# A change to a kernel

A Trainium2 kernel in raw Bass. Each change is traced through the code before it is run; then its result is given, and at the end why.

## The inputs

From the reference program:

~~~python
kernel_name = 'mk_gps_d1_gnn_r32_90b7ad'
~~~

The reference program's inputs, by name, type and shape:

~~~text
x: float32 [3125, 256]
src: int32 [50000]
dst: int32 [50000]
L0_gnn_W1: float32 [256, 512]
L0_gnn_b1: float32 [512]
L0_gnn_g1: float32 [512]
L0_gnn_bt1: float32 [512]
L0_gnn_W2: float32 [512, 256]
L0_gnn_b2: float32 [256]
L0_gnn_g2: float32 [256]
L0_gnn_bt2: float32 [256]
L0_gnn_eps_gin: float32 []
L0_mix_Wq: float32 [4, 256, 256]
L0_mix_Wk: float32 [4, 256, 256]
L0_mix_Wv: float32 [4, 256, 256]
L0_mix_Wo: float32 [4, 256, 256]
L0_mix_bo: float32 [4, 256]
L0_mix_ln1_g: float32 [4, 256]
L0_mix_ln1_b: float32 [4, 256]
L0_mix_W1: float32 [4, 256, 1024]
L0_mix_b1: float32 [4, 1024]
L0_mix_W2: float32 [4, 1024, 256]
L0_mix_b2: float32 [4, 256]
L0_mix_ln2_g: float32 [4, 256]
L0_mix_ln2_b: float32 [4, 256]
L0_ffn_router_w: float32 [8, 256]
L0_ffn_w1: float32 [8, 256, 256]
L0_ffn_b1: float32 [8, 256]
L0_ffn_w2: float32 [8, 256, 256]
L0_ffn_b2: float32 [8, 256]
~~~

## The kernel

This version passes the check below. Parts that the changes do not touch are left out, as marked.

~~~python
from contextlib import ExitStack
import concourse.bass as bass
from concourse import mybir
F32 = mybir.dt.float32
F16 = mybir.dt.float16
I32 = mybir.dt.int32
U32 = mybir.dt.uint32
ALU = mybir.AluOpType
ACT = mybir.ActivationFunctionType
AX = mybir.AxisListType.X
ds = bass.ds
N, D, L, E = 3125, 256, 4, 8
P = 128
TT = 125
TG = 5
GT = TT * TG
NG = N // GT
NT = N // TT
KC = D // P
FF = 4 * D
FC = FF // P
HEADS, DH = 8, 32
SCALE = DH ** -0.25
# ... lines 24 to 31 left out
GF = 2 * D
GC = GF // P
W_UP = 64.0
K_UP = 256.0
C_DOWN = 1.0 / (W_UP * K_UP)
PARTS = ((0, 375), (375, 250))
# ... lines 38 to 43 left out
def build(nc, a, stop=""):
    ctx = ExitStack()
    with ctx:
        def sb(name, shape, dt):
            return ctx.enter_context(nc.sbuf_tensor(name, shape, dt))
        def sem(name):
            return ctx.enter_context(nc.semaphore(name))
        X = sb("X", [TT, NT * D], F32)
        Z = sb("Z", [TT, (NT + 1) * D], F32)
        ft32 = sb("FT", [P, KC * N], F32)[:, :]
        FT = ft32.bitcast(F16).rearrange("p (s c n) -> p s c n", s=2, c=KC)
        KV = sb("KV", [P, 12800], F32)
        WAs = sb("WAs", [P, 2, WA], F16)
        wb32 = sb("WBs", [P, WB], F32)[:, :]
        hid32 = sb("HID", [P, FC * GT], F32)[:, :]
        WBs = wb32.bitcast(F16).rearrange("p (s n) -> p s n", s=2)
        HID = hid32.bitcast(F16).rearrange("p (s c n) -> p s c n", s=2, c=FC)
        H1 = sb("H1", [TT, TG, D], F32)
        QS = sb("QS", [TT, TG, D], F32)
# ... lines 63 to 70 left out
        IDF = sb("IDF", [P, P], F32)
        MASK = sb("MASK", [P, P], F32)
        EPSB = sb("EPSB", [TT, 2], F32)
# ... lines 74 to 80 left out
        KSUM = sb("KSUM", [P, KC, NG], F32)
# ... lines 82 to 84 left out
        CTX = hid32[:, 4000:4000 + KC * P].bitcast(F16).rearrange("p (s c n) -> p s c n", s=2, c=KC)
        M = sb("M", [P, 2, KC, D], F16)
        KR = KV[:, 0:KC * N].rearrange("p (c n) -> p c n", c=KC)
        V = KV[:TT, KC * N:KC * N + NT * D].bitcast(F16).rearrange("p (s n) -> p s n", s=2)
        KE = hid32[:, 0:KC * GT].rearrange("p (c n) -> p c n", c=KC)
        KT = hid32[:TT, KC * GT:KC * GT + 2 * TG * P].bitcast(F16).rearrange(
            "p (s m j c) -> p s m j c", s=2, m=KC, j=TG)
        XIN = QS
# ... lines 93 to 112 left out
        IOTA = sb("IOTA", [P, TT], F16)
        IDXR = sb("IDXR", [P, RING, 4], I32)
        LOC = sb("LOC", [P, RING, 2], F32)
        OH = sb("OH", [P, RING, 2, TT], F16)
        GAT = KV[:, 0:RING * 2 * D].bitcast(F16).rearrange("p (r c n) -> p r c n", r=RING, c=2)
        GPR = sb("GPR", [P, 3 * GC + 3 * KC], F32)
        GW1 = wb32[:, 0:KC * GF]
        TH = KV[:, 0:GC * N].rearrange("p (c n) -> p c n", c=GC)
        ZT = hid32[:, 0:KC * GT].rearrange("p (c n) -> p c n", c=KC)
# ... lines 122 to 124 left out
        BVE = sb("BVE", [P, 4, GC], F32)
        ID64 = sb("ID64", [TT, TT], F16)
        MWC = 8195
        MWS = MWC // NG
        MW = KV[:, 0:MWC].bitcast(F16).rearrange("p (s n) -> p s n", s=2)
        STM = wb32[:, KC * GF:KC * GF + MWS]
        RW = sb("RW", [P, 2, KC * E], F16)
        RWF = wb32[:, 3600:3600 + 2 * KC * E].rearrange("p (s n) -> p s n", s=2)
        EB1 = sb("EB1", [P, E * KC], F32)
# ... lines 134 to 139 left out
        CB = Z[:, 9 * NT * E:10 * NT * E].rearrange("p (t e) -> p t e", e=E)
        CBG = wb32[:TT, 3560:3560 + TG * E]
        CT = wb32[:E, 2670:2670 + GT]
        XHL = QN[:, :, :].bitcast(F16)
        FFP = ctx.enter_context(nc.psum_tensor("FFP", [P, 4, 512], F32))
        PT = ctx.enter_context(nc.psum_tensor("PT", [P, 2, 512], F32))
        TM = ctx.enter_context(nc.psum_tensor("TM", [P, 2, 512], F32))
        KTP = [b.rearrange("p b c -> p (b c)")[:TT, :TG * P].rearrange("p (j c) -> p j c", j=TG)
# ... lines 148 to 162 left out
        UX, U1, U2, U3 = Unit("x"), Unit("1"), Unit("2"), Unit("3")
        names = """list_step bn_step x_loaded x_used xn_hl_hi xn_hl_lo xn_stored z_init consts consts0 prm0_loaded prm_loaded wa_loaded wa_used wa_split wb_loaded wb_used wb_split k_mm k_evac k_max v_hi q_max qv_mm qv_evac q_exp q_sum q_rinv q_norm q_turned q_hi q_lo kmax_all k_bias ke ke_turned kt_hi kt_lo ctx_zero ctx_mm ctx_acc ctx_lo m_mm m_lo ao_mm ao_evac f1_mm g_hi g_lo f2_mm f2_evac eps_ready out_stored xhl_free held dst_loaded cnt cnt_mm g_list list_ready consts1 bias_step oh_loc oh_done agg_mm agg_add gw_loaded zs z_turned zt t_mm t_evac t_stat bn_mv bn_b xhl_loaded xhl_used th_relu th_hi th_lo y_mm y_evac y_stat r_relu r_turned x1 x_in_loaded x_in_used x_plus mw_loaded mw_used mw_split rw_lo x_tok log_mm log rt comb cbg cb_turned ct cb_mm cb_add e1_mm eg_hi eg_lo e2_mm e_out""".split()
        S = {n: sem(n) for n in names}
# ... lines 166 to 168 left out
        def hold(engine, semaphore, value):
            engine.wait_ge(semaphore, value)
            engine.sem_inc(S["held"], 1)
        def xt(t):
            return X[:, ds(t * D, D)]
        def ft(part, k, off, w):
            return FT[:, part, k, ds(off, w)]
        @block.sync
        def _(sp):
# ... lines 178 to 192 left out
            def store_xn(g):
                sp.wait_ge(S["xn_hl_lo"], g + 1)
                sp.dma_start(a["xn_hl"].rearrange("(g j p) d -> g p j d", g=NG, j=TG)[ds(g, 1)]
                             .rearrange("a p j d -> p (a j) d"), XHL).then_inc(S["xn_stored"], 16)
                sp.wait_ge(S["xn_stored"], 16 * g + 16)
                sp.sem_inc(S["xhl_free"], 1)
# ... lines 199 to 213 left out
            with sp.Fori(0, L) as l:
                sp.wait_ge(U1.lo, 15 * l + 13)
# ... lines 216 to 226 left out
                with sp.Fori(0, NG - 1) as g:
                    next_wa(l, g)
                    edges_of(l * NG + g + 1)
                next_wa(l, NG - 1)
            sp.wait_ge(S["f2_evac"], L * NG * TG + 1)
            sp.dma_start(GW1, a["gw1"]).then_inc(S["gw_loaded"], 16)
            sp.dma_start(GPR[:, :], a["gprm"]).then_inc(S["gw_loaded"], 16)
            sp.dma_start(RWF[:, 0, :], a["rw"]).then_inc(S["gw_loaded"], 16)
# ... lines 235 to 247 stand in the diff
                sp.wait_ge(S["e_out"], g * (E * TG) + E * TG + 1)
                sp.dma_start(a["out"].rearrange("(g j p) d -> g p j d", g=NG, j=TG)[ds(g, 1)].rearrange("a p j d -> p (a j) d"),
# ... lines 250 to 261 stand in the diff
            pool.sem_inc(S["wb_used"], 1)
            pool.sem_inc(S["q_norm"], 1)
            pool.sem_inc(S["x_tok"], 1)
            pool.memset(EXPO[:, :], -0.5).then_inc(S["consts0"], 1)
            pool.memset(IDF[:, :], 0.0).then_inc(S["consts0"], 1)
            pool.memset(MASK[:, :], 1.0).then_inc(S["consts0"], 1)
            pool.memset(SELF, W_UP).then_inc(S["consts0"], 1)
            pool.iota(KIDI[:, :], pattern=[[P, 2]], base=0, channel_multiplier=1).then_inc(S["consts0"], 1)
            pool.iota(IOTI, pattern=[[1, TT]], base=0, channel_multiplier=0).then_inc(S["consts0"], 1)
            pool.iota(R8I[:, :], pattern=[[-1, E]], base=E, channel_multiplier=0).then_inc(S["consts0"], 1)
# ... lines 272 to 277 left out
            pool.affine_select(out=SELF, in_=SELF, compare_op=ALU.is_ge, fill=0.0, base=0,
                               pattern=[[-2, L], [0, TT]], channel_multiplier=1).then_inc(S["consts0"], 1)
            pool.wait_ge(S["consts0"], 10)
            pool.affine_select(out=SELF, in_=SELF, compare_op=ALU.is_ge, fill=0.0, base=1,
                               pattern=[[2, L], [0, TT]], channel_multiplier=-1).then_inc(S["consts1"], 1)
            hold(pool, S["consts1"], 1)
# ... lines 284 to 289 left out
            pool.memset(Z[:, NT * D:(NT + 1) * D], 0.0).then_inc(S["consts"], 1)
            pool.memset(ONES, 1.0).then_inc(S["consts"], 1)
            pool.memset(CNT[:, 0:1], 0.0).then_inc(S["consts"], 1)
            pool.memset(CNT[:, NT:NT + 1], float(ER)).then_inc(S["consts"], 1)
            pool.tensor_scalar(ID64[:, :], IDF[:TT, :TT], W_UP, 0.0, ALU.mult, ALU.add).then_inc(S["consts"], 1)
            def rstd(U, u):
                hold(pool, U.moments, (u + 1) * TG)
                pool.tensor_scalar(U.VE[:, :], U.MV[:, :, 1], 1.0, EPS, ALU.mult, ALU.add).then_inc(U.scales, 1)
                pool.wait_ge(U.scales, 3 * u + 1)
                pool.tensor_tensor(U.RS[:, :], U.VE[:, :], EXPO[:TT, 0:TG], ALU.pow).then_inc(U.scales, 1)
                pool.wait_ge(U.scales, 3 * u + 2)
                pool.tensor_tensor(U.MR[:, :], U.MV[:, :, 0], U.RS[:, :], ALU.mult).then_inc(U.scales, 1)
            def split_a(i, g):
                hold(pool, S["wa_split"], 3 * i + 1)
                pool.tensor_scalar(STA[:, :], STA[:, :], W_UP, 0.0, ALU.mult, ALU.add).then_inc(S["wa_split"], 1)
# ... lines 305 to 333 left out
            hold(pool, S["xn_stored"], 16 * NG)
            with pool.Fori(0, L) as l:
                with pool.Fori(0, NG) as g:
                    n = l * NG + g
                    pool.wait_ge(S["q_turned"], n * 3 + 1)
                    for j in range(TG):
                        pool.wait_ge(S["q_rinv"], n * TG + j + 1)
                        pool.tensor_tensor(QN[:, j, :].rearrange("p (h c) -> p h c", h=HEADS),
                                           QS[:, j, :].rearrange("p (h c) -> p h c", h=HEADS),
                                           RINV[:, j, :].unsqueeze(2).to_broadcast([TT, HEADS, DH]), ALU.mult)\
                            .then_inc(S["q_norm"], 1)
                    split_b(n, g)
                hold(pool, S["ke"], (l + 1) * NG * KC)
                gathers(l * NG, range(0, 6))
                rstd(U2, l * NG)
                gathers(l * NG, range(6, RING))
                with pool.Fori(0, NG - 1) as g:
                    n = l * NG + g
                    gathers(n + 1, range(0, 9))
                    rstd(U2, n + 1)
                    gathers(n + 1, range(9, RING))
                    rstd(U1, n + NG)
                    split_a(n + NG, g)
                split_a(l * NG + 2 * NG - 1, NG - 1)
                rstd(U1, l * NG + 2 * NG - 1)
            def bn_scales(i, chunks, g0, b0):
                pool.wait_ge(S["bn_mv"], (GC, GC + KC)[i])
                pool.tensor_scalar(BVE[:, 0, :chunks], BMV[:, :chunks, 1], 1.0, EPS, ALU.mult, ALU.add).then_inc(S["bn_step"], 1)
                pool.wait_ge(S["bn_step"], 4 * i + 1)
                pool.tensor_tensor(BVE[:, 1, :chunks], BVE[:, 0, :chunks], EXPO[:, :chunks], ALU.pow).then_inc(S["bn_step"], 1)
                pool.wait_ge(S["bn_step"], 4 * i + 2)
                pool.tensor_tensor(BVE[:, 2, :chunks], BVE[:, 1, :chunks], GPR[:, g0:g0 + chunks], ALU.mult).then_inc(S["bn_step"], 1)
                pool.wait_ge(S["bn_step"], 4 * i + 3)
                pool.tensor_tensor(BVE[:, 0, :chunks], BVE[:, 2, :chunks], BMV[:, :chunks, 0], ALU.mult).then_inc(S["bn_step"], 1)
                pool.wait_ge(S["bn_step"], 4 * i + 4)
                pool.tensor_tensor(BVE[:, 3, :chunks], GPR[:, b0:b0 + chunks], BVE[:, 0, :chunks], ALU.subtract).then_inc(S["bn_b"], 1)
            pool.wait_ge(S["gw_loaded"], 80)
            pool.tensor_scalar(RWF[:, 1, :], RWF[:, 0, :], W_UP, 0.0, ALU.mult, ALU.add).then_inc(S["rw_lo"], 1)
            pool.wait_ge(S["rw_lo"], 1)
# ... lines 373 to 402 stand in the diff
            pe.sem_inc(S["ke_turned"], 2)
            pe.sem_inc(S["ctx_mm"], 2)
            for c in ("y_mm", "cb_mm"):
                pe.sem_inc(S[c], 1)
            pe.sem_inc(S["r_turned"], 1)
            pe.sem_inc(S["z_turned"], 1)
            pe.sem_inc(S["agg_mm"], RING)
            for U in (U1, U2, U3):
                pe.sem_inc(U.turned, 1)
            def turn(U, u, H, free, pairs=(0, 1, 2)):
                for i in pairs:
# ... lines 414 to 417 left out
                    for t in range(w // TT):
                        for c in range(KC):
                            last = pe.transpose(PT[:, i % 2, c * 250 + t * TT:c * 250 + (t + 1) * TT],
                                                H[:, 2 * i + t, c * P:(c + 1) * P], IDF[:TT, :TT])
                    last.then_inc(U.turned, 1)
            def mm3(out, lhs, rhs, chunks, more=False):
                for k in range(chunks):
                    for s, (x, y) in enumerate(PASSES):
                        last = pe.matmul(out, lhs(x, k), rhs(y, k), start=(k == 0 and s == 0),
                                         stop=(not more and k == chunks - 1 and s == len(PASSES) - 1))
                return last
            pe.wait_ge(S["consts"], 10)
            pe.wait_ge(S["cnt"], NT - 1)
            pe.matmul(TM[:, 0, 0:NT + 1], ONES[:TT], CNT[:, :], start=True, stop=True).then_inc(S["cnt_mm"], 1)
            pe.wait_ge(S["g_list"], 6)
            pe.matmul(TM[:, 1, :], ONES, DIAG.rearrange("p w h n -> p (w h n)"), start=True, stop=True).then_inc(S["cnt_mm"], 1)
            pe.wait_ge(S["list_ready"], 3)
            with pe.Fori(0, NG - 1) as g:
                turn(U1, g, H1, {0: (U1.lo, g * 3 + 1), 2: (U1.lo, g * 3 + 2)})
            def bias(out, l, w):
                return pe.matmul(out, SEL[:, ds(l, 1), :].rearrange("p a c -> p (a c)"), BIAS[:, w * D:(w + 1) * D],
                                 start=False, stop=True)
            def k_product(l, g, n):
                pe.wait_ge(U1.lo, 3 * n + 4)
                pe.wait_ge(S["k_evac"], 4 * n + 1)
                for m in range(KC):
                    for p, (off, w) in enumerate(PARTS):
# ... lines 445 to 453 left out
            def turn_q(n, pairs=(0, 1, 2)):
                for i in pairs:
# ... lines 456 to 459 left out
                    for t in range(w // TT):
                        for c in range(KC):
                            last = pe.transpose(PT[:, i % 2, c * 250 + t * TT:c * 250 + (t + 1) * TT],
# ... lines 463 to 476 left out
            def aggregate(n, u, free):
                pe.wait_ge(S["oh_done"], n * RING + 2 * u + 2)
                pe.wait_ge(*free)
                for h in range(2):
                    r = 2 * u + h
                    pe.wait_ge(gathered[u], 64 * n + 64)
                    for c in range(2):
                        for s in range(2):
                            last = pe.matmul(TM[:TT, u % 2, h * D:(h + 1) * D], OH[:, r, c, :], GAT[:, r, c, s * D:(s + 1) * D],
# ... lines 486 to 528 left out
            with pe.Fori(0, L) as l:
# ... lines 530 to 546 left out
                def turn_k(g, m):
# ... lines 548 to 550 left out
                    for j in range(TG):
                        last = pe.transpose(KTP[m][:, j, :], KE[:, m, j * TT:(j + 1) * TT], IDF[:, :])
                    last.then_inc(S["ke_turned"], 1)
                def context(g, m):
# ... lines 555 to 557 left out
                    for j in range(TG):
                        for s, (x, y) in enumerate(PASSES):
                            last = pe.matmul(TM[:, m, :P], V[:, x, ds(g * (TG * D) + (j * D + m * P), P)],
# ... lines 561 to 575 left out
                for m in range(KC):
                    for s, (x, y) in enumerate(PASSES):
                        last = pe.matmul(FFP[:, 0, m * D:(m + 1) * D], CTX[:, x, m, :],
# ... lines 579 to 592 left out
            with pe.Fori(0, NG) as g:
                for i, (off, w) in enumerate(PAIRS):
                    pe.wait_ge(S["zs"], g + 1)
                    pe.wait_ge(S["zt"], 3 * g + 1 + (1 if i == 2 else 0))
                    for t in range(w // TT):
                        for c in range(KC):
                            last = pe.transpose(PT[:, i % 2, c * 250 + t * TT:c * 250 + (t + 1) * TT],
                                                H1[:, 2 * i + t, c * P:(c + 1) * P], IDF[:TT, :TT])
                    last.then_inc(S["z_turned"], 1)
                pe.wait_ge(S["zt"], 3 * g + 4)
                for m in range(GC):
                    for p, (off, w) in enumerate(PARTS):
                        pe.wait_ge(S["t_evac"], 8 * g + 2 * m + p + 1)
                        for k in range(KC):
                            last = pe.matmul(FFP[:, 2 * (m % 2) + p, :w], GW1[:, k * GF + m * P:k * GF + (m + 1) * P],
                                             ZT[:, k, off:off + w], start=(k == 0), stop=(k == KC - 1))
                        last.then_inc(S["t_mm"], 1)
            pe.wait_ge(S["wa_split"], 3 * (L + 1) * NG)
            with pe.Fori(0, NG) as g:
                pe.wait_ge(S["th_lo"], g * GC + GC)
                pe.wait_ge(S["xhl_loaded"], 16 * g + 16)
                for m in range(KC):
                    for p, (off, w) in enumerate(PARTS):
                        pe.wait_ge(S["y_evac"], 4 * g + 2 * m + p + 1)
                        out = FFP[:, 2 * m + p, :w]
                        for k in range(GC):
                            for s, (x, y) in enumerate(PASSES):
                                pe.matmul(out, WAs[:, x, k * D + m * P:k * D + (m + 1) * P], HID[:, y, k, off:off + w],
                                          start=(k == 0 and s == 0), stop=False, skip_group_check=True)
                        tiles = range(off // TT, (off + w) // TT)
                        for j in tiles:
                            for s in range(2):
                                last = pe.matmul(FFP[:, 2 * m + p, j * TT - off:(j + 1) * TT - off],
                                                 XHL[:, j, s * D + m * P:s * D + (m + 1) * P], ID64[:, :],
                                                 start=False, stop=(j == tiles[-1] and s == 1), skip_group_check=True)
                        last.then_inc(S["y_mm"], 1)
            with pe.Fori(0, NG) as g:
                pe.wait_ge(S["r_relu"], KC * (g + 1))
                for j in range(TG):
                    if j != 1:
                        pe.wait_ge(S["x1"], g * TG + (j if j else 1))
                    for c in range(KC):
                        last = pe.transpose(TM[:TT, j % 2, c * P:(c + 1) * P], ZT[:, c, j * TT:(j + 1) * TT], IDF[:, :])
                    last.then_inc(S["r_turned"], 1)
            pe.wait_ge(S["rw_lo"], 3)
            with pe.Fori(0, NG) as g:
                turn(U3, g, H1, {0: (U3.lo, 3 * g + 1), 2: (U3.lo, 3 * g + 2)})
                pe.wait_ge(U3.lo, 3 * g + 4)
                pe.wait_ge(S["log"], g + 1)
                for j in range(TG):
# ... lines 643 to 680 stand in the diff
            def split_hi(stage, loaded, W, w, split, i, g):
                act.wait_ge(loaded, 16 * i + 16)
                act.activation(W[:, 0, ds(g * w, w)], stage[:, :], ACT.Copy, scale=W_UP).then_inc(split, 1)
            def split_hi_a(i, g):
                split_hi(STA, S["wa_loaded"], WAs, WAS, S["wa_split"], i, g)
            def ln_hi(U, u, g, scale, bias, pairs=(0, 1, 2)):
                for i in pairs:
                    off, w = PAIRS[i]
                    act.wait_ge(U.turned, 3 * u + i + 2)
                    for c in range(KC):
                        ps = PT[:, i % 2, c * 250:c * 250 + w]
                        act.activation(ft(0, c, g * GT + off, w), ps, ACT.Identity,
                                       bias=bias[:, c:c + 1], scale=scale[:, c:c + 1]).then_inc(U.hi, 1)
                        act.activation(ps, ps, ACT.Identity,
                                       bias=bias[:, c:c + 1], scale=scale[:, c:c + 1]).then_inc(U.hi, 1)
            act.wait_ge(S["prm0_loaded"], 48)
            act.activation(EPSB[:, 1:2], EPSB[:, 0:1], ACT.Identity, bias=1.0, scale=1.0).then_inc(S["eps_ready"], 1)
            act.wait_ge(S["eps_ready"], 1)
            def rows_of_xn(g):
                for j in range(TG):
# ... lines 701 to 703 left out
                    act.activation(XHL[:, j, 0:D], xt(g * TG + j), ACT.Copy).then_inc(S["xn_hl_hi"], 1)
                    act.activation(Z[:, ds(g * (TG * D) + j * D, D)], xt(g * TG + j), ACT.Copy,
                                   scale=EPSB[:, 1:2]).then_inc(S["z_init"], 1)
            rows_of_xn(0)
            split_hi_a(0, 0)
            with act.Fori(1, NG) as g:
                rows_of_xn(g)
                split_hi_a(g, g)
                ln_hi(U1, g - 1, g - 1, PR0[:, 0:KC], PR0[:, KC:2 * KC])
            def q_hi(g, n, pairs=(0, 1, 2)):
                for i in pairs:
                    off, w = PAIRS[i]
                    act.wait_ge(S["q_turned"], 3 * n + i + 2)
                    act.activation(FT[:, 0, :, ds(g * GT + off, w)],
                                   PT[:, i % 2, 0:500].rearrange("p (c w) -> p c w", c=KC)[:, :, :w],
                                   ACT.Copy, scale=W_UP).then_inc(S["q_hi"], 1)
            def phase_a(l, g, n, with_q, with_ln=False):
                for m in range(KC):
                    for p, (off, w) in enumerate(PARTS):
# ... lines 723 to 744 left out
            def gelu(n):
                for m in range(FC):
                    for p, (off, w) in enumerate(PARTS):
                        ps = FFP[:, 2 * (m % 2) + p, :w]
                        act.wait_ge(S["f1_mm"], 16 * n + 2 * m + p + 1)
                        act.activation(HID[:, 0, m, off:off + w], ps, ACT.Gelu, bias=PRM[:, 8 + m:9 + m],
                                       scale=1 / W_UP).then_inc(S["g_hi"], 1)
                        act.activation(ps, ps, ACT.Gelu, bias=PRM[:, 8 + m:9 + m],
                                       scale=1 / W_UP).then_inc(S["g_hi"], 1)
            with act.Fori(0, L) as l:
# ... lines 755 to 759 left out
                def k_exp(g, m):
                    act.wait_ge(S["ke_turned"], (l * NG + g) * KC + m + 1)
                    act.activation(KE[:, m, :], KR[:, m, ds(g * GT, GT)], ACT.Exp, bias=NKB[:, m:m + 1],
                                   scale=SCALE / W_UP, accum_out=KSUM[:, m, ds(g, 1)]).then_inc(S["ke"], 1)
# ... lines 764 to 782 left out
                hold(act, S["m_mm"], l + 1)
# ... lines 784 to 787 left out
                with act.Fori(1, NG - 1) as g:
                    n = l * NG + g
                    gelu(n)
                    ln_hi(U1, n + NG - 1, g - 1, PRM[:, 0:2], PRM[:, 2:4])
# ... lines 792 to 794 left out
                ln_hi(U1, n0 + 2 * NG - 2, NG - 2, PRM[:, 0:2], PRM[:, 2:4])
                split_hi_a(n0 + 2 * NG - 1, NG - 1)
            act.sem_inc(S["zt"], 1)
            act.sem_inc(S["t_evac"], 4)
            act.sem_inc(S["y_evac"], 4)
            act.sem_inc(S["ct"], 1)
            act.wait_ge(S["gw_loaded"], 80)
            with act.Fori(0, NG) as g:
                for i, (off, w) in enumerate(PAIRS):
                    act.wait_ge(S["z_turned"], 3 * g + i + 2)
                    act.activation(ZT[:, :, off:off + w],
                                   PT[:, i % 2, 0:500].rearrange("p (c w) -> p c w", c=KC)[:, :, :w],
                                   ACT.Copy).then_inc(S["zt"], 1)
                for m in range(GC):
                    for p, (off, w) in enumerate(PARTS):
                        act.wait_ge(S["t_mm"], 8 * g + 2 * m + p + 1)
                        act.activation(TH[:, m, ds(g * GT + off, w)], FFP[:, 2 * (m % 2) + p, :w], ACT.Identity,
                                       bias=GPR[:, m:m + 1]).then_inc(S["t_evac"], 1)
            act.wait_ge(S["bn_b"], 1)
            with act.Fori(0, NG) as g:
                for m in range(GC):
                    act.activation(TH[:, m, ds(g * GT, GT)], TH[:, m, ds(g * GT, GT)], ACT.Relu,
                                   bias=BVE[:, 3, m:m + 1], scale=BVE[:, 2, m:m + 1]).then_inc(S["th_relu"], 1)
                hold(act, S["y_mm"], 4 * g + 1)
                for m in range(GC):
                    hold(act, S["th_relu"], g * GC + m + 1)
                    act.activation(HID[:, 0, m, :], TH[:, m, ds(g * GT, GT)], ACT.Copy).then_inc(S["th_hi"], 1)
                for m in range(KC):
                    for p, (off, w) in enumerate(PARTS):
                        act.wait_ge(S["y_mm"], 4 * g + 2 * m + p + 2)
# ... lines 825 to 835 stand in the diff
                    act.activation(FT[:, 0, :, ds(g * GT + off, w)],
                                   PT[:, i % 2, 0:500].rearrange("p (c w) -> p c w", c=KC)[:, :, :w],
# ... lines 838 to 860 stand in the diff
                         ("f2_evac", 1), ("g_lo", 1)):
                v.sem_inc(S[s], c)
            v.sem_inc(U1.lo, 1)
            v.sem_inc(U2.lo, 1)
            v.sem_inc(U3.lo, 1)
            v.sem_inc(S["oh_loc"], RING)
            v.sem_inc(S["agg_add"], 1)
            for c in ("x1", "log", "cb_add", "e_out"):
                v.sem_inc(S[c], 1)
            v.sem_inc(S["eg_lo"], 4)
            def stats(U, u, src):
                for j in range(TG):
                    v.bn_stats(U.ST[:, j, :], src(j)).then_inc(U.stats, 1)
                hold(v, U.stats, u * TG + TG)
                for j in range(TG):
                    v.bn_aggr(U.MV[:, j, :], U.ST[:, j, :]).then_inc(U.moments, 1)
            def norm(U, u, src, dst):
                v.wait_ge(U.scales, 3 * u + 3)
                for j in range(TG):
                    v.tensor_scalar(dst(j), src(j), U.RS[:, j:j + 1], U.MR[:, j:j + 1], ALU.mult,
                                    ALU.subtract).then_inc(U.h, 1)
            def ln_lo(U, u, g, pairs=(0, 1, 2)):
                for i in pairs:
                    off, w = PAIRS[i]
                    v.wait_ge(U.hi, 12 * u + 4 * (i + 1))
                    v.tensor_tensor(FT[:, 1, :, ds(g * GT + off, w)],
                                    PT[:, i % 2, 0:500].rearrange("p (c w) -> p c w", c=KC)[:, :, :w],
                                    FT[:, 0, :, ds(g * GT + off, w)], ALU.subtract).then_inc(U.lo, 1)
            tile_of = lambda g: lambda j: X[:, ds(g * (TG * D) + j * D, D)]
            def first_norms(g, before, after):
                norm(UX, g, tile_of(g), tile_of(g))
                if after:
                    hold(v, S["x_loaded"], 16 * g + 32)
                    stats(UX, g + 1, tile_of(g + 1))
                if before:
                    v.wait_ge(U1.turned, 3 * (g - 1) + 1)
                    norm(U1, g - 1, tile_of(g - 1), lambda j: H1[:, j, :])
                hold(v, UX.h, (g + 1) * TG)
                stats(U1, g, tile_of(g))
                for j in range(TG):
                    v.wait_ge(S["xn_hl_hi"], g * TG + j + 1)
                    last = v.tensor_tensor(XHL[:, j, D:2 * D], tile_of(g)(j), XHL[:, j, 0:D], ALU.subtract)
                last.then_inc(S["xn_hl_lo"], 1)
                if before:
                    ln_lo(U1, g - 1, g - 1)
            hold(v, S["x_loaded"], 16)
            stats(UX, 0, tile_of(0))
# ... lines 908 to 911 left out
            for t in range(1, NT):
                v.tensor_scalar(JUNK[:, t, :], DSTF, float(t * TT), 0.0, ALU.is_lt, ALU.add,
# ... lines 914 to 975 left out
            def one_hot(n, u):
# ... lines 977 to 981 left out
                for r in (2 * u, 2 * u + 1):
                    v.wait_ge(S["oh_loc"], (n + 1) * RING + r + 1)
                    for c in range(2):
                        last = v.tensor_scalar(OH[:, r, c, :], IOTA[:, :], LOC[:, r, c:c + 1], None, ALU.is_equal)
# ... lines 986 to 1054 left out
                st1 = lambda j: tile_stats(U1, n + NG, g, S["f2_evac"], n, j)
# ... lines 1056 to 1104 left out
            with v.Fori(0, L) as l:
# ... lines 1106 to 1169 left out
                normalise(U1, n4 + NG, NG - 1, H1)
            v.wait_ge(U1.h, (L + 1) * NT)
            hold(v, S["agg_add"], L * NG * RING + 1)
            with v.Fori(0, NG) as g:
                v.wait_ge(S["z_turned"], 3 * g + 1)
                v.tensor_copy(H1[:, :, :], Z[:, ds(g * (TG * D), TG * D)].rearrange("p (j d) -> p j d", j=TG)).then_inc(S["zs"], 1)
                for m in range(GC):
                    for p, (off, w) in enumerate(PARTS):
                        hold(v, S["t_evac"], 8 * g + 2 * m + p + 5)
                        v.bn_stats(BST[:, m, ds(g * 12 + p * 6, 6)], TH[:, m, ds(g * GT + off, w)]).then_inc(S["t_stat"], 1)
            v.wait_ge(S["t_stat"], NG * GC * 2)
            for m in range(GC):
                v.bn_aggr(BMV[:, m, :], BST[:, m, :]).then_inc(S["bn_mv"], 1)
            hold(v, S["bn_b"], 1)
            v.sem_inc(S["xhl_used"], 1)
            with v.Fori(0, NG) as g:
                for m in range(GC):
                    v.wait_ge(S["th_hi"], g * GC + m + 1)
                    v.tensor_tensor(HID[:, 1, m, :], TH[:, m, ds(g * GT, GT)], HID[:, 0, m, :], ALU.subtract)\
                        .then_inc(S["th_lo"], 1)
                for m in range(KC):
                    for p, (off, w) in enumerate(PARTS):
                        hold(v, S["y_evac"], 4 * g + 2 * m + p + 5)
                        v.bn_stats(BST[:, m, ds(g * 12 + p * 6, 6)], Y[:, m, ds(g * GT + off, w)]).then_inc(S["y_stat"], 1)
                v.sem_inc(S["xhl_used"], 1)
            v.wait_ge(S["y_stat"], NG * KC * 2)
            for m in range(KC):
                v.bn_aggr(BMV[:, m, :], BST[:, m, :]).then_inc(S["bn_mv"], 1)
            hold(v, S["bn_mv"], GC + KC)
            with v.Fori(0, NG) as g:
                for j in range(TG):
                    x = X[:, ds(g * (TG * D) + j * D, D)]
                    if j == 0:
# ... lines 1203 to 1215 stand in the diff
                                    PT[:, i % 2, 0:500].rearrange("p (c w) -> p c w", c=KC)[:, :, :w],
                                    FT[:, 0, :, ds(g * GT + off, w)], ALU.subtract).then_inc(U3.lo, 1)
# ... lines 1218 to 1223 stand in the diff
            v.wait_ge(S["log"], NG + 1)
            v.tensor_reduce(RM[:, 0, :], LG[:, :, :], AX, ALU.max).then_inc(S["rt"], 1)
            v.wait_ge(S["rt"], 1)
            v.tensor_tensor(wide(0), LG[:, :, :], per(0), ALU.subtract).then_inc(S["rt"], 1)
            v.wait_ge(S["rt"], 3)
            v.tensor_reduce(RM[:, 1, :], wide(1), AX, ALU.add).then_inc(S["rt"], 1)
            v.wait_ge(S["rt"], 4)
            v.reciprocal(RM[:, 2, :], RM[:, 1, :]).then_inc(S["rt"], 1)
            v.wait_ge(S["rt"], 5)
            v.tensor_tensor(wide(2), wide(1), per(2), ALU.mult).then_inc(S["rt"], 1)
            n = 6
            src = 2
            for k in range(2):
# ... lines 1237 to 1241 left out
                v.tensor_tensor(wide(4), wide(3), r8, ALU.mult).then_inc(S["rt"], 1)
# ... lines 1243 to 1247 left out
                if k == 0:
                    v.wait_ge(S["rt"], n)
                    v.scalar_tensor_tensor(wide(7), wide(5), -2.0, wide(2), ALU.mult, ALU.add).then_inc(S["rt"], 1)
# ... lines 1251 to 1253 left out
            v.tensor_tensor(RM[:, 0, :], RM[:, 3, :], RM[:, 4, :], ALU.add).then_inc(S["rt"], 1)
            v.tensor_tensor(wide(0), wide(5), wide(6), ALU.add).then_inc(S["rt"], 1)
            v.wait_ge(S["rt"], n + 2)
            v.tensor_scalar(RM[:, 1, :], RM[:, 0, :], 1e-12, None, ALU.max).then_inc(S["rt"], 1)
            v.tensor_tensor(wide(1), wide(0), wide(2), ALU.mult).then_inc(S["rt"], 1)
            v.wait_ge(S["rt"], n + 4)
            v.reciprocal(RM[:, 2, :], RM[:, 1, :]).then_inc(S["rt"], 1)
            v.wait_ge(S["rt"], n + 5)
            v.tensor_tensor(wide(3), wide(1), per(2), ALU.mult).then_inc(S["rt"], 1)
# ... lines 1263 to 1296 stand in the diff
    import concourse.bacc as bacc
    from concourse.bass_utils import run_bass_kernel_spmd
    i = {k: np.asarray(v) for k, v in inputs.items()}
    def cols(w):
        w = w.reshape(*w.shape[:-2], w.shape[-2] // P, P, w.shape[-1])
        w = np.moveaxis(w, -3, -2)
        return w.reshape(*w.shape[:-2], -1)
    def pad(w, n):
# ... lines 1305 to 1314 left out
    data = {
# ... lines 1316 to 1318 left out
        "bias": np.repeat(np.concatenate([i["L0_mix_bo"], i["L0_mix_b2"]], -1), 2, axis=0),
        "eps": i["L0_gnn_eps_gin"].reshape(1, 1),
        "wa": wa.reshape(L + 1, P, NG, WAS),
        "wb": wb.reshape(L, P, NG, WBS),
# ... lines 1323 to 1341 left out
~~~

## The check

Each version is built for the chip and then run in the instruction-level simulator with its race detector on. The run must end, and the outputs must be finite and agree with the reference within bounds. A version can fail by a data race, a semaphore race, a deadlock, NaN or inf, wrong values, a read of memory that it has not written, or a refusal by the build. The simulator fills memory that was never written with NaN and refuses most reads of bytes that still belong to an earlier tile.

## Change 1, to the kernel above

~~~diff
--- before.py
+++ after.py
@@ -235,13 +235,14 @@
             sp.dma_start(EB1[:, :], a["eb1"]).then_inc(S["gw_loaded"], 16)
             sp.dma_start(EB2, a["eb2"]).then_inc(S["gw_loaded"], 16)
             with sp.Fori(0, NG) as g:
+                sp.wait_ge(S["x_in_used"], g + 1)
+                sp.dma_start(XIN[:, :, :], a["x"].rearrange("(g j p) d -> g p j d", g=NG, j=TG)[ds(g, 1)]
+                             .rearrange("a p j d -> p (a j) d")).then_inc(S["x_in_loaded"], 16)
+            with sp.Fori(0, NG) as g:
                 sp.wait_ge(S["xhl_used"], g + 1)
                 sp.dma_start(XHL, a["xn_hl"].rearrange("(g j p) d -> g p j d", g=NG, j=TG)[ds(g, 1)]
                              .rearrange("a p j d -> p (a j) d")).then_inc(S["xhl_loaded"], 16)
             with sp.Fori(0, NG) as g:
-                sp.wait_ge(S["x_in_used"], g + 1)
-                sp.dma_start(XIN[:, :, :], a["x"].rearrange("(g j p) d -> g p j d", g=NG, j=TG)[ds(g, 1)]
-                             .rearrange("a p j d -> p (a j) d")).then_inc(S["x_in_loaded"], 16)
                 sp.wait_ge(S["mw_used"], g + 1)
                 sp.dma_start(STM, a["mw"][:, ds(g, 1), :].rearrange("p a c -> p (a c)")).then_inc(S["mw_loaded"], 16)
             with sp.Fori(0, NG) as g:
@@ -250,12 +251,6 @@
                              X[:, ds(g * (TG * D), TG * D)].rearrange("p (j d) -> p j d", j=TG))\
                     .then_inc(S["out_stored"], 16)
             sp.wait_ge(S["out_stored"], 16 * NG)
-            if stop == "mix":
-                sp.wait_ge(S["f2_evac"], L * NG * TG + 1)
-                sp.wait_ge(S["xn_stored"], 16 * NG)
-                sp.dma_start(a["out"].rearrange("(t p) d -> p t d", t=NT), X[:, :].rearrange("p (t d) -> p t d", t=NT))\
-                    .then_inc(S["out_stored"], 16)
-                sp.wait_ge(S["out_stored"], 16)
         @block.gpsimd
         def _(pool):
             pool.sem_inc(S["wa_used"], 1)
@@ -373,30 +368,25 @@
             pool.tensor_copy(RW[:, 0, :], RWF[:, 1, :]).then_inc(S["rw_lo"], 1)
             pool.wait_ge(S["rw_lo"], 2)
             pool.tensor_tensor(RW[:, 1, :], RWF[:, 1, :], RW[:, 0, :], ALU.subtract).then_inc(S["rw_lo"], 1)
-            bn_scales(0, GC, GC, 2 * GC)
-            bn_scales(1, KC, 3 * GC + KC, 3 * GC + 2 * KC)
+            hold(pool, U1.h, (L + 1) * NT)
             pool.sem_inc(S["x_in_used"], 1)
-            pool.sem_inc(S["mw_used"], 1)
             with pool.Fori(0, NG) as g:
                 xg = X[:, ds(g * TG * D, TG * D)].rearrange("p (j d) -> p j d", j=TG)
                 pool.wait_ge(S["x_in_loaded"], 16 * g + 16)
                 pool.tensor_tensor(xg, xg, XIN[:, :, :], ALU.add).then_inc(S["x_plus"], 1)
                 hold(pool, S["x_plus"], g + 1)
                 pool.sem_inc(S["x_in_used"], 1)
-                hold(pool, S["mw_loaded"], 16 * g + 16)
-                pool.tensor_scalar(STM, STM, W_UP, 0.0, ALU.mult, ALU.add).then_inc(S["mw_split"], 1)
-                hold(pool, S["mw_split"], 3 * g + 1)
-                pool.tensor_copy(MW[:, 0, ds(g * MWS, MWS)], STM).then_inc(S["mw_split"], 1)
-                pool.wait_ge(S["mw_split"], 3 * g + 2)
-                pool.tensor_tensor(MW[:, 1, ds(g * MWS, MWS)], STM, MW[:, 0, ds(g * MWS, MWS)],
-                                   ALU.subtract).then_inc(S["mw_split"], 1)
-                hold(pool, S["mw_split"], 3 * g + 3)
-                pool.sem_inc(S["mw_used"], 1)
-            with pool.Fori(0, NG) as g:
-                rstd(U3, g)
+            bn_scales(0, GC, GC, 2 * GC)
+            bn_scales(1, KC, 3 * GC + KC, 3 * GC + 2 * KC)
+            rstd(U3, 0)
+            def add_tokens(g):
                 xg = X[:, ds(g * TG * D, TG * D)].rearrange("p (j d) -> p j d", j=TG)
                 pool.wait_ge(U3.h, (g + 1) * TG)
                 pool.tensor_tensor(xg, xg, H1[:, :, :], ALU.add).then_inc(S["x_tok"], 1)
+            with pool.Fori(0, NG - 1) as g:
+                add_tokens(g)
+                rstd(U3, g + 1)
+            add_tokens(NG - 1)
         @block.tensor
         def _(pe):
             pe.sem_inc(S["q_turned"], 1)
@@ -643,38 +633,61 @@
                     last = mm3(TM[:TT, 0, j * E:(j + 1) * E], lambda x, k: ft(x, k, g * GT + j * TT, TT),
                                lambda y, k: RW[:, y, k * E:(k + 1) * E], KC)
                 last.then_inc(S["log_mm"], 1)
-            with pe.Fori(0, NG) as g:
+            def turn_combine(g):
                 pe.wait_ge(S["cbg"], g + 1)
                 pe.wait_ge(S["ct"], 2 * g + 1)
                 for j in range(TG):
                     last = pe.transpose(PT[:E, j // 4, (j % 4) * TT:(j % 4 + 1) * TT], CBG[:, j * E:(j + 1) * E], IDF[:TT, :TT])
                 last.then_inc(S["cb_turned"], 1)
+            def combine_b2(g):
                 pe.wait_ge(S["ct"], 2 * g + 3)
                 for j in range(TG):
-                    if j != 1:
-                        pe.wait_ge(S["cb_add"], g * TG + (j if j else 1))
+                    if j == 0:
+                        pe.wait_ge(S["e_out"], g * (E * TG) + 1)
+                    if j > 1:
+                        pe.wait_ge(S["cb_add"], g * TG + j)
                     pe.matmul(TM[:TT, j % 2, :D], CT[:, j * TT:(j + 1) * TT], EB2, start=True, stop=True)\
                         .then_inc(S["cb_mm"], 1)
-            pe.wait_ge(S["mw_split"], 3 * NG)
-            pe.wait_ge(S["cb_add"], NT + 1)
-            with pe.Fori(0, NG) as g:
-                with pe.Fori(0, E // 2) as h:
-                    for q in range(2):
-                        e, x = h * 2 + q, g * E + h * 2 + q
-                        for m in range(KC):
-                            pe.wait_ge(S["eg_lo"], 4 * x + 2 * m + 2)
-                            for p, (off, w) in enumerate(PARTS):
-                                mm3(FFP[:, 2 * m + p, :w],
-                                    lambda s, k: MW[:, s, ds(e * (4 * D) + (k * D + m * P), P)],
-                                    lambda s, k: ft(s, k, g * GT + off, w), KC).then_inc(S["e1_mm"], 1)
-                    for q in range(2):
-                        e, x = h * 2 + q, g * E + h * 2 + q
+                pe.wait_ge(S["cb_add"], (g + 1) * TG + 1)
+            def e1(g, e, m):
+                pe.wait_ge(S["eg_lo"], 4 * (g * E + e) + 2 * m + 2)
+                for p, (off, w) in enumerate(PARTS):
+                    mm3(FFP[:, 2 * m + p, :w],
+                        lambda s, k: MW[:, s, ds(e * (4 * D) + (k * D + m * P), P)],
+                        lambda s, k: ft(s, k, g * GT + off, w), KC).then_inc(S["e1_mm"], 1)
+            def e2(g, e, q, tiles):
+                x = g * E + e
+                for j in tiles:
+                    if j == 0:
                         pe.wait_ge(S["eg_lo"], 4 * x + 4 + 4)
-                        for j in range(TG):
-                            if j != 1:
-                                pe.wait_ge(S["e_out"], x * TG + (j if j else 1))
-                            mm3(TM[:TT, j % 2, :D], lambda s, k: HID[:, s, 2 * q + k, j * TT:(j + 1) * TT],
-                                lambda s, k: MW[:, s, ds(e * (4 * D) + (2 * D + k * D), D)], KC).then_inc(S["e2_mm"], 1)
+                    if j != 1:
+                        pe.wait_ge(S["e_out"], x * TG + (j if j else 1))
+                    mm3(TM[:TT, j % 2, :D], lambda s, k: HID[:, s, 2 * q + k, j * TT:(j + 1) * TT],
+                        lambda s, k: MW[:, s, ds(e * (4 * D) + (2 * D + k * D), D)], KC).then_inc(S["e2_mm"], 1)
+            def expert_step(g, e, q, following):
+                if following:
+                    e1(*following, 0)
+                e2(g, e, q, (0, 1))
+                if following:
+                    e1(*following, 1)
+                e2(g, e, q, (2, 3, 4))
+            def expert_group(g, last):
+                combine_b2(g)
+                with pe.Fori(0, E // 2 - 1) as h:
+                    expert_step(g, h * 2, 0, (g, h * 2 + 1))
+                    expert_step(g, h * 2 + 1, 1, (g, h * 2 + 2))
+                if not last:
+                    turn_combine(g + 1)
+                expert_step(g, E - 2, 0, (g, E - 1))
+                expert_step(g, E - 1, 1, None if last else (g + 1, 0))
+            pe.wait_ge(S["mw_used"], NG + 1)
+            pe.wait_ge(S["log"], NG + 1)
+            e1(0, 0, 0)
+            e1(0, 0, 1)
+            turn_combine(0)
+            with pe.Fori(0, NG - 1) as g:
+                expert_group(g, False)
+            expert_group(NG - 1, True)
         @block.scalar
         def _(act):
             act.sem_inc(S["k_evac"], 1)
@@ -825,11 +838,14 @@
                         act.activation(Y[:, m, ds(g * GT + off, w)], FFP[:, 2 * m + p, :w], ACT.Identity,
                                        bias=GPR[:, 3 * GC + m:3 * GC + m + 1], scale=1 / W_UP).then_inc(S["y_evac"], 1)
             act.wait_ge(S["bn_b"], 2)
+            hold(act, S["th_lo"], NG * GC)
             with act.Fori(0, NG) as g:
                 act.wait_ge(S["r_turned"], g * TG + 1)
                 for c in range(KC):
                     act.activation(ZT[:, c, :], Y[:, c, ds(g * GT, GT)], ACT.Relu, bias=BVE[:, 3, c:c + 1],
                                    scale=BVE[:, 2, c:c + 1]).then_inc(S["r_relu"], 1)
+                hold(act, S["mw_loaded"], 16 * g + 16)
+                act.activation(MW[:, 0, ds(g * MWS, MWS)], STM, ACT.Copy, scale=W_UP).then_inc(S["mw_split"], 1)
             with act.Fori(0, NG) as g:
                 for i, (off, w) in enumerate(PAIRS):
                     act.wait_ge(U3.turned, 3 * g + i + 2)
@@ -838,23 +854,35 @@
                                    ACT.Copy).then_inc(U3.hi, 1)
             act.wait_ge(S["rt"], 2)
             act.activation(RT[:, 1, :, :], RT[:, 0, :, :], ACT.Exp).then_inc(S["rt"], 1)
-            with act.Fori(0, NG) as g:
+            def combine_up(g):
                 act.wait_ge(S["cb_turned"], g + 1)
                 act.wait_ge(S["cb_mm"], g * TG + 1)
                 act.activation(CT[:, 0:4 * TT], PT[:E, 0, 0:4 * TT], ACT.Copy).then_inc(S["ct"], 1)
                 act.activation(CT[:, 4 * TT:GT], PT[:E, 1, 0:TT], ACT.Copy).then_inc(S["ct"], 1)
-            with act.Fori(0, NG) as g:
-                with act.Fori(0, E // 2) as h:
-                    for q in range(2):
-                        e, x = h * 2 + q, g * E + h * 2 + q
-                        for m in range(KC):
-                            for p, (off, w) in enumerate(PARTS):
-                                ps = FFP[:, 2 * m + p, :w]
-                                hold(act, S["e1_mm"], 4 * x + 2 * m + p + 1)
-                                act.activation(HID[:, 0, 2 * q + m, off:off + w], ps, ACT.Gelu,
-                                               bias=EB1[:, ds(e * KC + m, 1)], scale=1 / W_UP).then_inc(S["eg_hi"], 1)
-                                act.activation(ps, ps, ACT.Gelu, bias=EB1[:, ds(e * KC + m, 1)],
-                                               scale=1 / W_UP).then_inc(S["eg_hi"], 1)
+            def expert_gelu(g, e, q):
+                x = g * E + e
+                for m in range(KC):
+                    for p, (off, w) in enumerate(PARTS):
+                        ps = FFP[:, 2 * m + p, :w]
+                        hold(act, S["e1_mm"], 4 * x + 2 * m + p + 1)
+                        act.activation(HID[:, 0, 2 * q + m, off:off + w], ps, ACT.Gelu,
+                                       bias=EB1[:, ds(e * KC + m, 1)], scale=1 / W_UP).then_inc(S["eg_hi"], 1)
+                        act.activation(ps, ps, ACT.Gelu, bias=EB1[:, ds(e * KC + m, 1)],
+                                       scale=1 / W_UP).then_inc(S["eg_hi"], 1)
+            def expert_group(g, last):
+                with act.Fori(0, E // 2 - 1) as h:
+                    expert_gelu(g, h * 2 + 1, 1)
+                    expert_gelu(g, h * 2 + 2, 0)
+                if not last:
+                    combine_up(g + 1)
+                expert_gelu(g, E - 1, 1)
+                if not last:
+                    expert_gelu(g + 1, 0, 0)
+            expert_gelu(0, 0, 0)
+            combine_up(0)
+            with act.Fori(0, NG - 1) as g:
+                expert_group(g, False)
+            expert_group(NG - 1, True)
         @block.vector
         def _(v):
             for s, c in (("x_used", 1), ("qv_evac", 1), ("q_lo", 1), ("kt_lo", 2), ("ctx_acc", 2), ("ao_evac", 1),
@@ -1203,13 +1231,16 @@
                         v.wait_ge(S["x_plus"], g + 1)
                     v.wait_ge(S["r_turned"], g * TG + j + 2)
                     v.tensor_tensor(x, TM[:TT, j % 2, :D], x, ALU.add).then_inc(S["x1"], 1)
+                v.wait_ge(S["mw_split"], g + 1)
+                v.scalar_tensor_tensor(MW[:, 1, ds(g * MWS, MWS)], STM, W_UP, MW[:, 0, ds(g * MWS, MWS)], ALU.mult,
+                                       ALU.subtract).then_inc(S["mw_used"], 1)
             hold(v, S["x1"], NT + 1)
-            with v.Fori(0, NG) as g:
-                tile = lambda j: X[:, ds(g * (TG * D) + j * D, D)]
-                stats(U3, g, tile)
+            def last_norm(g, after):
                 v.wait_ge(U3.turned, 3 * g + 1)
                 v.wait_ge(S["x_tok"], g + 1)
-                norm(U3, g, tile, lambda j: H1[:, j, :])
+                norm(U3, g, tile_of(g), lambda j: H1[:, j, :])
+                if after:
+                    stats(U3, g + 1, tile_of(g + 1))
                 for i, (off, w) in enumerate(PAIRS):
                     v.wait_ge(U3.hi, 3 * g + i + 1)
                     v.tensor_tensor(FT[:, 1, :, ds(g * GT + off, w)],
@@ -1218,6 +1249,10 @@
                 v.wait_ge(S["log_mm"], g + 1)
                 v.tensor_scalar(LG[:, ds(g * TG, TG), :].rearrange("p t e -> p (t e)"), TM[:TT, 0, 0:TG * E], 1 / W_UP, None,
                                 ALU.mult).then_inc(S["log"], 1)
+            stats(U3, 0, tile_of(0))
+            with v.Fori(0, NG - 1) as g:
+                last_norm(g, True)
+            last_norm(NG - 1, False)
             wide = lambda k: RT[:, k, :, :]
             per = lambda k: RM[:, k, :].unsqueeze(2).to_broadcast([TT, NT, E])
             r8 = R8[:, :].unsqueeze(1).to_broadcast([TT, NT, E])
@@ -1263,34 +1298,55 @@
             v.wait_ge(S["rt"], n + 6)
             v.tensor_scalar(CB[:, :, :], wide(3), 1 / W_UP, None, ALU.mult).then_inc(S["comb"], 1)
             hold(v, S["comb"], 1)
-            with v.Fori(0, NG) as g:
+            def combine_tile(g):
                 v.wait_ge(S["ct"], 2 * g + 1)
                 v.tensor_copy(CBG, RT[:, 3, ds(g * TG, TG), :].rearrange("p t e -> p (t e)")).then_inc(S["cbg"], 1)
+            def expert_lo(g, e, q, m, p):
+                off, w = PARTS[p]
+                v.wait_ge(S["eg_hi"], 8 * (g * E + e) + 4 * m + 2 * p + 2)
+                v.tensor_tensor(HID[:, 1, 2 * q + m, off:off + w], FFP[:, 2 * m + p, :w],
+                                HID[:, 0, 2 * q + m, off:off + w], ALU.subtract).then_inc(S["eg_lo"], 1)
+            def expert_out(g, e, j):
+                x = g * E + e
+                xt_ = X[:, ds(g * (TG * D) + j * D, D)]
+                v.wait_ge(S["e2_mm"], x * TG + j + 1)
+                v.wait_ge(S["e_out"], x * TG + 1)
+                v.scalar_tensor_tensor(xt_, TM[:TT, j % 2, :D],
+                                       CB[:, :, :].rearrange("p t e -> p (t e)")[:, ds(g * (TG * E) + e + j * E, 1)],
+                                       xt_, ALU.mult, ALU.add).then_inc(S["e_out"], 1)
+            def expert_step(g, e, following, q):
+                lo = lambda m, p: expert_lo(*following, q, m, p) if following else None
+                lo(0, 0)
+                expert_out(g, e, 0)
+                lo(0, 1)
+                expert_out(g, e, 1)
+                lo(1, 0)
+                expert_out(g, e, 2)
+                lo(1, 1)
+                expert_out(g, e, 3)
+                expert_out(g, e, 4)
+            def expert_group(g, last):
                 for j in range(TG):
                     x = X[:, ds(g * (TG * D) + j * D, D)]
                     if j == 0:
                         v.wait_ge(S["x_tok"], g + 2)
                     v.wait_ge(S["cb_mm"], g * TG + j + 2)
                     v.tensor_tensor(x, TM[:TT, j % 2, :D], x, ALU.add).then_inc(S["cb_add"], 1)
-            hold(v, S["cb_add"], NT + 1)
-            with v.Fori(0, NG) as g:
-                with v.Fori(0, E // 2) as h:
-                    for q in range(2):
-                        x = g * E + h * 2 + q
-                        for m in range(KC):
-                            for p, (off, w) in enumerate(PARTS):
-                                v.wait_ge(S["eg_hi"], 8 * x + 4 * m + 2 * p + 2)
-                                v.tensor_tensor(HID[:, 1, 2 * q + m, off:off + w], FFP[:, 2 * m + p, :w],
-                                                HID[:, 0, 2 * q + m, off:off + w], ALU.subtract).then_inc(S["eg_lo"], 1)
-                    for q in range(2):
-                        e, x = h * 2 + q, g * E + h * 2 + q
-                        for j in range(TG):
-                            xt_ = X[:, ds(g * (TG * D) + j * D, D)]
-                            v.wait_ge(S["e2_mm"], x * TG + j + 1)
-                            v.wait_ge(S["e_out"], x * TG + 1)
-                            v.scalar_tensor_tensor(xt_, TM[:TT, j % 2, :D],
-                                                   CB[:, :, :].rearrange("p t e -> p (t e)")[:, ds(g * (TG * E) + e + j * E, 1)],
-                                                   xt_, ALU.mult, ALU.add).then_inc(S["e_out"], 1)
+                hold(v, S["cb_add"], (g + 1) * TG + 1)
+                with v.Fori(0, E // 2 - 1) as h:
+                    expert_step(g, h * 2, (g, h * 2 + 1), 1)
+                    expert_step(g, h * 2 + 1, (g, h * 2 + 2), 0)
+                if not last:
+                    combine_tile(g + 1)
+                expert_step(g, E - 2, (g, E - 1), 1)
+                expert_step(g, E - 1, None if last else (g + 1, 0), 0)
+            combine_tile(0)
+            for m in range(KC):
+                for p in range(2):
+                    expert_lo(0, 0, 0, m, p)
+            with v.Fori(0, NG - 1) as g:
+                expert_group(g, False)
+            expert_group(NG - 1, True)
 _SHAPES = {}
 def kernel(**inputs):
     import numpy as np
~~~

### Trace

1. Hunks in order.
 - SP 235: the XIN loads (`x_in_used`, `x_in_loaded`, QS bytes) become a loop of their own before the XHL loop. The STM loop (`mw_used`, `mw_loaded`) stands alone after it.
 - SP 250: the `stop == "mix"` store goes.
 - Pool 373: the X add moves before `bn_scales`, behind `hold(pool, U1.h, (L + 1) * NT)`. The MW split and both `mw_used` increments go. `add_tokens` and `rstd(U3, …)` are interleaved.
 - PE 643: the combine and expert products are pipelined over PT, TM 0/1, FFP 0..3. There is a new wait `mw_used` >= NG + 1.
 - ACT 825: hold on `th_lo`; MW's high half is written from STM (`mw_split`).
 - ACT 838: combine and gelu are pipelined.
 - DVE 1203: MW's low half from STM, incrementing `mw_used`; `last_norm` is peeled.
 - DVE 1263: combine and expert outputs are pipelined.

2. XIN load. SP waits `x_in_used` >= g + 1. Pool gives one increment after the U1.h hold, then one per trip, so values 1..5 serve g = 0..4. Does QS still have a reader? Pool's own QN products and the rest of the last layer's query work come before the final U1 norm (count 5 * 25 = 125), which Pool's hold waits for. XIN is QS and XHL is QN, so the two load loops use different buffers.

3. The add itself: `pool.tensor_tensor(xg, xg, XIN[:, :, :], ALU.add)`. Could DVE still be reading X? The last U1 norm reads X and increments U1.h, and `(L + 1) * NT` counts every such increment. DVE next touches X behind `x_plus` >= g + 1. Each Pool trip also holds on `x_plus`. This closes.

4. Does Pool arrive at `bn_scales` in time? The add loop depends only on SP's XIN loop, which depends only on Pool, U1.h and earlier SP work. After it SP reaches XHL, whose first credit is `v.sem_inc(S["xhl_used"], 1)`, after DVE's `hold(v, S["bn_b"], 1)`. Pool gives that bn_b after its adds, from `bn_mv` = 4 (GC). No circle: nothing in the adds waits for bn_mv.

5. XHL loop: credits are one before the loop and one per trip, so g = 4 needs 5 and gets it after trip 3. SP leaves it and meets the STM loop: `sp.wait_ge(S["mw_used"], g + 1)`. At g = 0 it needs `mw_used` >= 1.

6. Who increments `mw_used` before that? In the old code Pool ran `pool.sem_inc(S["mw_used"], 1)` once before its loop and once per trip, total 6. The diff removes both. The only added increment is DVE's `scalar_tensor_tensor(MW[:, 1, …], STM, W_UP, …).then_inc(S["mw_used"], 1)`, NG = 5 in all.

7. Does another engine prime it? The printed starts are:
 - Pool: `wa_used`, `wb_used`, `q_norm`, `x_tok` and later `x_in_used`.
 - PE: `q_turned`, `ke_turned`, `ctx_mm`, `y_mm`, `cb_mm`, `r_turned`, `z_turned`, `agg_mm`, the U turned.
 - ACT: `k_evac` and later `zt`, `t_evac`, `y_evac`, `ct`.
 - DVE: the tuple ending `("f2_evac", 1), ("g_lo", 1)`, then lo, `oh_loc`, `agg_add`, `x1`, `log`, `cb_add`, `e_out`, `eg_lo`, and later `xhl_used`.
 None is `mw_used`. Some lines are left out, but they are the same before and after. An extra increment there would have let the old SP load STM for g = 1 while Pool was still splitting g = 0, which a version passing the race detector does not do. The hunk offsets (+1, -5, -10, +13, +16, +28, +31, +35) agree from one header to the next, which speaks against a hidden hunk.

8. The chain at g = 0. DVE's MW instruction waits `mw_split` >= 1. That comes from ACT after `hold(act, S["mw_loaded"], 16 * g + 16)`, that is 16. That comes from SP's STM load, which waits `mw_used` >= 1. That comes from DVE's MW instruction. The ring has no credit. PE's `pe.wait_ge(S["mw_used"], NG + 1)` wants 6, which is one primer plus five: the count itself shows the primer is expected and missing.

9. Is the ring reached? ACT gets through `bn_b` >= 2 and `th_lo` >= NG * GC = 20, given by DVE's finished loop. It writes ZT for g = 0 (r_turned has its primer, 1) and stops at `mw_loaded` >= 16. PE turns five tiles for r_relu >= 2; DVE adds the five tiles of g = 0 and stops at `mw_split`. PE then waits for r_relu >= 4 and stops. Pool waits in `rstd(U3, 0)` for moments from DVE. SP waits in the STM loop. All five stand still.

10. Could something fail before that point? The ZT write sits in hid32[0:1250], and that part of HID is read by the y products and by `th_lo`, and written by `th_hi`. The last y products precede `y_evac`, and `bn_b` 2 follows all of these through `y_stat` and `bn_mv`. The new hold on `th_lo` makes ACT itself see DVE's reads of TH done. The regions for MW over TH are never written, since ACT stops first. No earlier race shows up.

11. Legality of the new MW operand: DVE `scalar_tensor_tensor` takes STM and MW, both in SBUF at 128 partitions from partition 0, so both start in one quadrant. The Trainium skill's hang over inputs in different quadrants does not apply. ACT Copy from fp32 SBUF to fp16 SBUF is ordinary.

12. The later pipelining, briefly. In the expert loop, `e1(*following, 0)` for x + 1 waits `eg_lo` >= 4(x + 1) + 2 = 4x + 6. With the primer 4, that is the first two halves of x, so the counts fit. `e2` waits 4x + 8, all four halves of x. `cb_add` and `e_out` primers are kept. `combine_b2` for g waits `ct` >= 2g + 3, supplied by `combine_up(g)` before the first group and inside the previous one. None of this is reached.

13. Forecast: the `mw_used` ring has no starting credit on any schedule. SP, ACT, DVE, PE and Pool all wait for ever in trip 0 of the MW split. A deadlock comes first.

Verdict before the run: it deadlocks (chance of passing: 3 in 100).

### Result

The version deadlocked.

~~~text
DeadlockException: Deadlock detected!
simulate(): machine quiescent with 5 timeline(s) still parked — deadlock:
  Core 0: SP waits for DVE, DVE waits for ACT, ACT waits for SP.
  The program has branches, so an instruction said to be still to come may never run.
  Core 0: SP is stuck at I-11353 (FusedRegOps, just before kernel.py:247): mw_used (Sem218) is 0 and must be >= 1. DVE I-10366 (TensorScalarPtr, kernel.py:1235) would add 1, but comes 1 instruction after I-11993, where DVE is stuck.
  Core 0: DVE is stuck at I-11993 (FusedRegOps, just before kernel.py:1235): mw_split (Sem219) is 0 and must be >= 1. ACT I-6629 (Activation, kernel.py:848) would add 1, but comes 2 instructions after I-6622, where ACT is stuck.
  Core 0: ACT is stuck at I-6622 (EventSemaphore, just before kernel.py:848): mw_loaded (Sem217) is 0 and must be >= 16. SP I-765 (DMACopy, kernel.py:247) would add 16, but comes 1 instruction after I-11353, where SP is stuck.
  Core 0: PE is stuck at I-11503 (FusedRegOps, just before kernel.py:625): r_relu (Sem211) is 2 and must be >= 4. ACT I-6609 (Activation, kernel.py:845) adds 1 on each pass of its loop, and ACT is stuck in that loop at I-6622; 1 more instruction would add to it.
  Core 0: PL is stuck at I-1438 (EventSemaphore, just before kernel.py:292): ln3_moments (Sem122) is 0 and must be >= 5. DVE I-10382 (BNStatsAggregate, kernel.py:904) would add 1, but comes 11 instructions after I-11993, where DVE is stuck; 9 more instructions would add to it.
~~~

## Trying a fix

Steps 6 to 8 of the trace found this: `mw_used` is 0 and SP must see 1, so `mw_loaded` and `mw_split` stay at 0 too. With the waits as written, a repair must supply one starting credit. Pool's old place after both `bn_scales` calls keeps the order already checked for the first STM load.

~~~diff
--- before.py
+++ after.py
@@ -379,4 +379,5 @@
             bn_scales(0, GC, GC, 2 * GC)
             bn_scales(1, KC, 3 * GC + KC, 3 * GC + 2 * KC)
+            pool.sem_inc(S["mw_used"], 1)
             rstd(U3, 0)
             def add_tokens(g):
~~~

One credit from Pool and four from DVE cover SP's wait for 5 at g = 4; DVE's fifth makes the 6 that PE awaits. Each DVE increment follows the SP wait and load of its trip, so no semaphore race is added. Pool reaches the credit without needing STM. The remaining risk is the expert pipeline, which never ran; its printed counts for `eg_lo`, `e_out`, `ct` and `cb_add` agree. Chance of passing: 88 in 100.

The patched version passed the check.

The run confirms that one starting credit on `mw_used` was the whole repair the check needed, and that the combine and expert pipeline behind it passes with its printed counts; the patched version was not run on a chip. The patch cures the fault. Pool's starting increments, beside `x_tok`, may be another place for the credit; that placement was not run.

## Why change 1 failed

The rule is the code's own: a loader that waits for a release before it fills a staging buffer needs one credit that does not depend on its own loads into that buffer. Before the change Pool gave it with `pool.sem_inc(S["mw_used"], 1)` ahead of its split loop.

A chip would hang too: the Trainium skill's page on debugging hangs lists unsatisfiable semaphore waits as a cause of kernel hangs.

The trace in hindsight. Steps 6 to 8 decided it, and they hold. Step 9's stopping places match the message. Step 13 is wrong to put all five engines in trip 0 of the MW split: PE waits in the second trip of its turning loop and Pool waits in `rstd(U3, 0)`, as step 9 has it.

Step 7 touched left-out start lines, but argued from the passing version why no credit hides there; the zero that the message reports settles that doubt. Step 12 was not reached in the failing run. The patched version ran through that pipeline and passed with its waits as the change wrote them.

To carry over. When a change moves the release of a staging buffer to another engine, count every increment of its semaphore, the starting credit included, against the loader's first wait and the consumer's final wait.
